# A change to a kernel

A Trainium2 kernel in Tile. Each change is traced through the code before it is run; then its result is given, and at the end why.

## The inputs

From the reference program:

~~~python
kernel_name = 'mk_conv_seq_d2_conv_nhwc512_17ea09'
~~~

The reference program's inputs, by name, type and shape:

~~~text
x: float32 [8, 32, 32, 512]
L0_conv_gn_scale: float32 [512]
L0_conv_gn_bias: float32 [512]
L0_conv_w_qkv: float32 [512, 1536]
L0_conv_b_qkv: float32 [1536]
L0_conv_w_out: float32 [512, 512]
L0_conv_b_out: float32 [512]
L1_conv_ln_g: float32 [512]
L1_conv_ln_b: float32 [512]
L1_conv_wq: float32 [512, 512]
L1_conv_bq: float32 [512]
L1_conv_wv: float32 [512, 512]
L1_conv_bv: float32 [512]
L1_conv_dw_w: float32 [512, 1, 7, 7]
L1_conv_dw_b: float32 [512]
L1_conv_pw_w: float32 [2, 512, 1, 1]
L1_conv_mq_w: float32 [512, 512]
L1_conv_mq_b: float32 [512]
L1_conv_mk_w: float32 [512, 512]
L1_conv_mk_b: float32 [512]
L1_conv_mv_w: float32 [512, 512]
L1_conv_mv_b: float32 [512]
L1_conv_mo_w: float32 [512, 512]
L1_conv_mo_b: float32 [512]
L1_conv_mlp_w: float32 [512, 512]
L1_conv_mlp_b: float32 [512]
~~~

## The kernel

This version passes the check below. Parts that the changes do not touch are left out, as marked.

~~~python
from contextlib import ExitStack
import concourse.bass as bass
import concourse.tile as tile
from concourse import mybir
from concourse.bass import ds, ts
from concourse.masks import make_identity
from concourse._compat import with_exitstack
F32 = mybir.dt.float32
I32 = mybir.dt.int32
AF = mybir.ActivationFunctionType
ALU = mybir.AluOpType
AX = mybir.AxisListType
PSUM = bass.MemoryType.PSUM
DRAM = bass.MemoryType.DRAM
P = 128
B = 8
H = W = 32
S = H * W
C = 512
NC = C // P
NT = S // P
QB = 512
NQB = S // QB
NQT = QB // P
NH = 8
HD = 64
NHP = NH // 2
GRP = 16
G = 16
NS = G * G
KS = 7
SQ = 32
NSQ = P // SQ
PADS = 2
EARLY = 6
PADW = W + 6
PADH = H + 5
class InOrder:
    class Engine:
        def __init__(self, tc, engine):
            self.tc, self.engine = tc, engine
        def __getattr__(self, name):
            op = getattr(self.engine, name)
            def issue(*args, **kwargs):
                return self.tc.keep_in_program_order(op(*args, **kwargs))
            return issue
    def __init__(self, tc):
        self.nc = tc.nc
        for name in ("tensor", "vector", "scalar", "gpsimd", "sync"):
            setattr(self, name, InOrder.Engine(tc, getattr(tc.nc, name)))
    def __getattr__(self, name):
        return getattr(self.nc, name)
class Attention:
    @staticmethod
    def by_blocks(keys):
        return keys.rearrange("p (j q s) -> p s j q", s=NSQ, q=SQ)
    def __init__(self, nc, ident, ps_mm, ps_sc, ps_av, work, dram=None):
        self.nc, self.ident, self.work, self.dram = nc, ident, work, dram
        self.ps_mm, self.ps_sc, self.ps_av = ps_mm, ps_sc, ps_av
        self.av = self.sums = None
    def scores(self, u):
        nc, n = self.nc, u["tiles"]
        nk = 2 * QB // n
        if u["at"] == 0:
            self.sums = self.work.tile([P, NQT, 2], F32, tag="sums", name="sums", bufs=3)
        u["sums"] = self.sums
        sc = [self.ps_sc.tile([P, 2 * QB], F32, tag="sc", name="sc") for _ in range(2)]
# ... lines 68 to 79 left out
        nmax = [self.work.tile([P, NQT], F32, tag="nmax", name="nmax", bufs=6) for _ in range(2)]
# ... lines 81 to 85 left out
        for h in range(2):
            e = self.work.tile([P, 2 * QB], F32, tag="e", name="e", bufs=2)
# ... lines 88 to 94 left out
    def moved(self, u, h):
        nc, shape = self.nc, [P, NSQ, NS // P, NQT, SQ]
        sq = self.work.tile(shape, F32, tag="sq", name="sq", bufs=2)
        nc.vector.transpose(
            sq.rearrange("p s j i q -> p i (s j) q"),
            u["e"][h].rearrange("p (i b q) -> p i b q", i=NQT, q=SQ),
        )
        there = self.dram.tile([P, NSQ, NS // P * QB // NSQ], F32, tag="sq_d", name="sq_d", bufs=4)
        nc.sync.dma_start(there, sq.rearrange("p s j i q -> p s (j i q)"))
        u["et", h] = self.work.tile(shape, F32, tag="et", name="et", bufs=2)
        nc.sync.dma_start(
            u["et", h].rearrange("p r j i q -> p r (j i q)"),
            there.rearrange("(r k) s x -> (k s) r x", r=NSQ),
        )
    def product(self, u):
        self.av = self.ps_av.tile([P, QB], F32, tag="av", name="av")
        av = self.av.rearrange("p (i r q) -> p r i q", i=NQT, q=SQ)
        nkt = NS // P
        for j in range(nkt):
            for h in range(2):
                self.nc.tensor.matmul(
                    av[ds(h * HD, HD)],
                    lhsT=u["v"](j, h),
                    rhs=u["et", h][:, :, j],
                    start=(j == 0),
                    stop=(j == nkt - 1),
                )
    def share(self, sums):
        nc = self.nc
        rs = self.work.tile([P, NQT, 2], F32, tag="rs2", name="rs2", bufs=2)
        nc.vector.reciprocal(rs, sums)
        self.rep = self.work.tile([P, QB], F32, tag="rep", name="rep", bufs=1)
        nc.vector.tensor_copy(
            self.rep.rearrange("p (n d) -> p n d", d=HD),
            rs.rearrange("p i h -> p (i h)").unsqueeze(2).to_broadcast([P, 2 * NQT, HD]),
        )
    def turn(self):
        nc = self.nc
        ps = self.ps_mm.tile([P, QB], F32, tag="mm", name="mm")
        for i in range(NQT):
            nc.tensor.transpose(ps[:, ts(i, P)], self.rep[:, ts(i, P)], self.ident)
        self.inv = self.work.tile([P, QB], F32, tag="inv", name="inv", bufs=1)
        nc.scalar.copy(self.inv, ps)
    def scale(self, out):
        self.nc.vector.tensor_tensor(out, self.av, self.inv, ALU.mult)
class MovedAttention(Attention):
    def push(self, before, after, **u):
# ... lines 142 to 144 left out
        if n == 0:
            self.sq = self.work.tile([P, 2, NSQ, NT, 2, SQ], F32, tag="sq", name="sq")
# ... lines 147 to 154 left out
    def moved(self):
        et = self.work.tile([P, 2, NSQ, NT, 2, SQ], F32, tag="et", name="et")
        for s in range(NSQ):
            for r in range(NSQ):
                self.nc.sync.dma_start(
                    et[ds(s, SQ, NSQ), :, r].rearrange("p h j n q -> p h (j n q)"),
                    self.sq[ts(r, SQ), :, s].rearrange("p h j n q -> p h (j n q)"),
                )
        return et
    def part(self, et, v, half, first):
        if half == 0 and first:
            self.av = self.ps_av.tile([P, QB], F32, tag="av", name="av")
# ... lines 167 to 207 left out
):
# ... lines 209 to 211 left out
    const = ctx.enter_context(tc.tile_pool(name="const", bufs=1))
    dram = ctx.enter_context(tc.tile_pool(name="dram", bufs=1, space=DRAM))
    ps_mm = ctx.enter_context(tc.tile_pool(name="ps_mm", bufs=3, space=PSUM))
    ps_sc = ctx.enter_context(tc.tile_pool(name="ps_sc", bufs=2, space=PSUM))
    ps_av = ctx.enter_context(tc.tile_pool(name="ps_av", bufs=1, space=PSUM))
    ident = const.tile([P, P], F32, tag="ident", name="ident")
    make_identity(nc, ident)
    minus_half = const.tile([P, NC], F32, tag="minus_half", name="minus_half")
    nc.gpsimd.memset(minus_half, -0.5)
    mid = [dram.tile([S, C], F32, tag=f"mid{b}", name=f"mid{b}") for b in range(B)]
    hat_d = [dram.tile([P, NT, C], F32, tag=f"hat{b}", name=f"hat_d{b}") for b in range(B)]
    def mm_tile():
        return ps_mm.tile([P, QB], F32, tag="mm", name="mm")
    def by_chunk(w):
        return w.rearrange("(c p) o -> p c o", p=P)
    def load_w(pool, w, name):
        t = pool.tile([P, NC, w.shape[1]], F32, tag=name, name=name)
        nc.sync.dma_start(t, by_chunk(w))
        return t
    def load_cols(pool, v, name):
        t = pool.tile([P, v.shape[0] // P], F32, tag=name, name=name)
        with nc.allow_non_contiguous_dma(reason="a vector onto partitions"):
            nc.sync.dma_start(t, v.rearrange("(c p) -> p c", p=P))
        return t
    def load_row(pool, v, name):
        t = pool.tile([P, C], F32, tag=name, name=name)
        nc.sync.dma_start(t, v.partition_broadcast(P))
        return t
    def add_cols(dst, w, vec, on_scalar=False):
        n = dst.shape[1]
        ps = mm_tile()
# ... lines 243 to 257 left out
    def add_row(pool, dst, w, vec):
        rep = pool.tile([P, NC, P], F32, tag="rep", name="rep_w", bufs=1)
        nc.vector.tensor_copy(rep, vec.unsqueeze(2).to_broadcast([P, NC, P]))
        ps = mm_tile()
        for c in range(NC):
            nc.tensor.matmul(
                ps, lhsT=rep[:, c, :], rhs=w[:, c, :], start=(c == 0), stop=(c == NC - 1)
            )
        nc.vector.tensor_tensor(dst, ps, dst, ALU.add)
    def rstd(dst, var, eps):
        nc.vector.tensor_scalar(dst, var, eps, None, ALU.add)
        nc.gpsimd.tensor_tensor(dst, dst, minus_half[:, 0 : dst.shape[1]], ALU.pow)
    def project(lhsT, rhs):
        ps = mm_tile()
        out = ps[:, 0 : rhs(0).shape[-1]]
        for c in range(NC):
            nc.tensor.matmul(out, lhsT=lhsT(c), rhs=rhs(c), start=(c == 0), stop=(c == NC - 1))
        return out
    due = []
    def at(place, step):
        due.append((place, len(due), step))
    def run_due(until):
        now = sorted(x for x in due if x[0] < until)
        due[:] = [x for x in due if x[0] >= until]
        for x in now:
            x[2]()
    o_d = [dram.tile([P, NC, NS], F32, tag=f"o{b}", name=f"o_d{b}") for b in range(B)]
    def conv_pad(pad, ps, bq_row, half):
        nc.vector.tensor_tensor(
            pad[:, ds(3 + half * (H // 2), H // 2), ds(3, W)],
            ps.rearrange("p (i j) -> p i j", j=W),
            bq_row.rearrange("p (i j) -> p i j", j=W),
            ALU.add,
        )
    def conv_tap(acc, pad, dww, cb, i, first, part=None):
        u, v = divmod(i, KS)
        tap = dww[:, cb, i : i + 1]
        src = pad[:, ds(u, G, 2), ds(v, G, 2)]
        acc = acc.rearrange("p (i j) -> p i j", j=G)
        if part is not None:
            to = acc if first else part.rearrange("p (i j) -> p i j", j=G)
            nc.scalar.activation(to, src, AF.Copy, scale=tap)
            if not first:
                nc.gpsimd.tensor_tensor(acc, to, acc, ALU.add)
        elif first:
            nc.vector.tensor_scalar(acc, src, tap, None, ALU.mult)
        else:
            nc.vector.scalar_tensor_tensor(acc, src, tap, acc, ALU.mult, ALU.add)
    with ExitStack() as l0:
        wp = l0.enter_context(tc.tile_pool(name="w0", bufs=1))
        work = l0.enter_context(tc.tile_pool(name="work0", bufs=2))
        nc = InOrder(tc)
        NX = 2
        NX_T = 3
        xs = {}
        def load_x(b, t):
            if b < B:
                xs[b, t] = work.tile([P, C], F32, tag="x", name="x", bufs=NX)
                nc.gpsimd.dma_start(xs[b, t], x_tok[b][ts(t, P), :])
        x2 = work.tile([P, NC, QB], F32, tag="xT", name="x2", bufs=NX_T)
        for t in range(NQT):
            xs[0, t] = work.tile([P, C], F32, tag="attT", name="x0", bufs=NQB * NHP)
# ... lines 320 to 322 left out
        wqkv = wp.tile([P, NC, 3 * C], F32, tag="wqkv", name="wqkv")
# ... lines 324 to 330 left out
        def load_weight(w):
            room_w["w"] = work.tile([P, NC, C], F32, tag="w", name="w", bufs=1)
            nc.gpsimd.dma_start(room_w["w"], by_chunk(w))
# ... lines 334 to 337 left out
        gmat = wp.tile([P, P], F32, tag="gmat", name="gmat")
# ... lines 339 to 349 left out
        att = MovedAttention(nc, ident, ps_mm, ps_sc, ps_av, work)
        xTs, qkv = {}, {}
        def norm_steps(b, start, places):
            room = {}
            def turn(t):
                blk, i = divmod(t, NQT)
                if i == 0:
                    xTs[b, blk] = work.tile([P, NC, QB], F32, tag="xT", name="xT", bufs=NX_T)
                if t == 0:
                    room["stats"] = work.tile([P, NC, NT // 2, 6], F32, tag="stats", name="stats", bufs=1)
# ... lines 360 to 367 left out
            def two_tiles(i):
                blk, half = divmod(i, NQT // 2)
                for c in range(NC):
                    nc.vector.bn_stats(
                        room["stats"][:, c, i, :], xTs[b, blk][:, c, ts(half, 2 * P)]
                    )
            def gather():
                mv = room["mv"] = work.tile([P, NC, 2], F32, tag="mv", name="mv")
                stats = room["stats"]
                for c in range(NC):
                    nc.vector.bn_aggr(mv[:, c, :], stats[:, c, :, :].rearrange("p s f -> p (s f)"))
            def means():
                mv = room["mv"]
                ps = mm_tile()
                nc.tensor.matmul(ps[:, 0:NC], lhsT=gmat, rhs=mv[:, :, 0], start=True, stop=True)
                mu = room["mu"] = work.tile([P, NC], F32, tag="mu", name="mu")
                nc.vector.tensor_copy(mu, ps[:, 0:NC])
                dev = room["dev"] = work.tile([P, NC], F32, tag="dev", name="dev")
                nc.vector.tensor_tensor(dev, mv[:, :, 0], mu, ALU.subtract)
                nc.vector.tensor_tensor(dev, dev, dev, ALU.mult)
                nc.vector.tensor_tensor(dev, dev, mv[:, :, 1], ALU.add)
            def deviations():
                ps = mm_tile()
                nc.tensor.matmul(ps[:, 0:NC], lhsT=gmat, rhs=room["dev"], start=True, stop=True)
                room["rs"] = work.tile([P, NC], F32, tag="rs", name="rs")
                rstd(room["rs"], ps[:, 0:NC], 1e-6)
                nc.vector.tensor_tensor(room["rs"], room["rs"], gsc, ALU.mult)
                room["add"] = work.tile([P, NC], F32, tag="nadd", name="nadd")
                nc.vector.tensor_tensor(room["add"], room["mu"], room["rs"], ALU.mult)
                nc.vector.tensor_tensor(room["add"], gbi, room["add"], ALU.subtract)
# ... lines 398 to 418 left out
        def qkv_steps(b, hp, places):
            room = qkv[b, hp] = {}
            def rows(name, w0, bias, blk):
                if name == "q":
                    out = room[name, blk] = work.tile([P, QB], F32, tag=name, name=name, bufs=3)
                elif blk == 0:
                    room[name] = work.tile([P, S], F32, tag=name, name=name)
                xT = xTs[b, blk]
                ps = project(lambda c: wqkv[:, c, ds(w0, P)], lambda c: xT[:, c, :])
                if name == "k":
                    out = room[name].rearrange("p (s j q) -> p s j q", s=NSQ, q=SQ)
                    out, ps = out[:, :, ts(blk, NQT), :], att.by_blocks(ps)
                scale = 1.0 if name == "k" else 1.0 / HD
                nc.scalar.activation(out, ps, AF.Identity, bias=bias, scale=scale)
            def values(t0):
                v = work.tile([P, NQT, P], F32, tag="v", name="v", bufs=3)
# ... lines 435 to 458 left out
        def out_steps(b, attT, places, last=False):
# ... lines 460 to 463 left out
            def row(name, t):
                k = (t if name == "xr" else NT + t) // NQT
                if not last or k >= NX_T:
                    return work.tile([P, C], F32, tag="xr", name=name, bufs=5)
                if k not in rows:
                    rows[k] = work.tile([P, NC, QB], F32, tag="xT", name="rows", bufs=NX_T)
                return rows[k][:, t % NQT, :]
            def fetch(t):
                room[t] = row("xr", t)
                nc.gpsimd.dma_start(room[t], src[:, t, :])
            def add(t):
                nc.gpsimd.tensor_tensor(room[t], room[t], bout, ALU.add)
            def out(t):
                room["ps", t] = project(
                    lambda c: attT[c, t // NQT][:, ts(t % NQT, P)], lambda c: room_w["w"][:, c, :]
                )
            def summed(t):
                xr = room[t]
                nc.vector.tensor_tensor(xr, room["ps", t], xr, ALU.add)
                to_mid.dma_start(dst[:, t, :], xr)
                stats = work.tile([P, 6], F32, tag="stats1", name="stats1", bufs=2)
                mv = room["mv", t] = work.tile([P, 3], F32, tag="mv1", name="mv1", bufs=3)
                nc.vector.bn_stats(stats, xr)
                nc.vector.bn_aggr(mv[:, 0:2], stats)
                rstd(mv[:, 2:3], mv[:, 1:2], 1e-5)
            def norm(t):
                xr, mv = room[t], room["mv", t]
                hat = row("hat", t)
                nc.vector.tensor_scalar(
                    hat, xr, mv[:, 0:1], mv[:, 2:3], ALU.subtract, ALU.mult
                )
                nc.gpsimd.tensor_tensor(hat, hat, lng_row, ALU.mult)
                nc.gpsimd.tensor_tensor(hat, hat, lnb_row, ALU.add)
                to_hat.dma_start(hat_d[b][:, t, :], hat)
            for t in range(NT):
                for place, what in zip(places[t], (fetch, add, out, summed, norm)):
                    at(place, lambda t=t, what=what: what(t))
        def attention_out(attT, hp, qt, n, et, sums, room):
            blk, t = divmod(qt, NQT)
            half = t // 2
            at(n + 0.02, lambda: att.part(et, room["v"], half, True))
            at(n + 1.02, lambda: att.part(et, room["v"], half, False))
            if half == 0:
                return
            def scale():
                t = attT[hp, blk] = work.tile([P, QB], F32, tag="attT", name="attT", bufs=NQB * NHP)
                att.scale(t)
            at(n + 0.9, lambda: att.share(sums))
            at(n + 1.04, att.turn)
            at(n + 1.85, scale)
        def last_places(n, t):
            place = n + (1.1 if t < NQT else 4) + 0.05 * t
            ready = n - 3.5 + 0.1 * t if t < 6 else place - 0.2
            added = ready + 1.3 if t < 6 else place - 0.07
            return ready, added, place, place + 0.001, place + 0.0775
        conv = {}
        def conv_prep():
            conv["bq"] = wp.tile([P, C], F32, tag="bq_x", name="bq_x")
            nc.gpsimd.dma_start(conv["bq"], bq.partition_broadcast(P))
            conv["dww"] = wp.tile([P, NC, KS * KS], F32, tag="dww_x", name="dww_x")
            nc.gpsimd.dma_start(conv["dww"], dw_w.rearrange("(c p) a u v -> p c (a u v)", p=P))
            conv["pad"] = wp.tile([P, PADH, PADW], F32, tag="pad_x", name="pad_x")
            nc.gpsimd.memset(conv["pad"], 0.0)
            conv["part"] = wp.tile([P, 2, NS], F32, tag="part_x", name="part_x")
        def conv_chunk(b, cb, n):
            room = {}
            def operand():
                room["hat"] = work.tile([P, NT, P], F32, tag="hat_x", name="hat_x", bufs=1)
                nc.sync.dma_start(room["hat"], hat_d[b][:, :, ts(cb, P)])
            def fill(par):
                room["ps", par] = project(
                    lambda c: room["hat"][:, par * NC + c, :], lambda c: room_w["w"][:, c, :]
                )
            def fill_end(par):
                conv_pad(conv["pad"], room["ps", par], conv["bq"], par)
            def tap(i, name, part):
                first = name not in room
                if first:
                    room[name] = work.tile([P, NS], F32, tag=name, name=name, bufs=2 if part else 1)
                conv_tap(
                    room[name], conv["pad"], conv["dww"], cb, i, first,
                    conv["part"][:, i % 2, :] if part else None,
                )
            def joined():
                nc.gpsimd.tensor_tensor(room["oa"], room["od"], room["oa"], ALU.add)
                nc.gpsimd.dma_start(o_d[b][:, cb, :], room["oa"])
            loaded, starts, counts, end = conv_plan[cb]
            at(n + loaded, operand)
            for par, place in enumerate(starts):
                at(n + place, lambda par=par: fill(par))
                at(n + int(place) + 0.85 + 0.03 * par, lambda par=par: fill_end(par))
            i = 0
            for unit, by_scalar, by_vector in counts:
                early = by_scalar if unit == end else by_scalar // 2
                for k in range(by_scalar):
                    place = 0.05 + 0.01 * k if k < early else 0.9 + 0.01 * k
                    at(n + unit + place, lambda i=i: tap(i, "oa", True))
                    i += 1
                for k in range(by_vector):
                    place = 0.86 + 0.01 * k if unit != end else 0.1 + 0.01 * k
                    at(n + unit + place, lambda i=i: tap(i, "od", False))
                    i += 1
            assert i == KS * KS
            at(n + end + 0.84, joined)
        conv_plan = [
            (20.5, (24.3, 25.3),
# ... lines 570 to 577 left out
        ]
        per = NHP * NT
        first_places = [
            (-1, -1, 1.3, -1, 0.3, 2.3),
# ... lines 582 to 603 left out
        for b in range(B):
            first = b * per
            for hp in range(1, NHP):
                places = first_places if b == 0 else pair_places
                qkv_steps(b, hp, [first + p for p in places[hp]])
            if b + 1 < B:
                norm_steps(b + 1, first, norm_places)
                qkv_steps(b + 1, 0, [first + per + p for p in pair_places[0]])
            if b > 0:
                chunks = [(b - 2, cb) for cb in range(2, NC)] + [(b - 1, cb) for cb in range(2)]
                if b == 1:
                    at(first + 15.6, lambda: load_weight(wq))
                else:
                    for place, w in ((0.95, w_out), (7.6, wq), (9.95, w_out), (15.6, wq)):
                        at(first + place, lambda w=w: load_weight(w))
                for i, cb in chunks:
                    if 0 <= i < EARLY:
                        conv_chunk(i, cb, first - per * (b - 1 - i))
                if b + 1 == B:
                    at(first + 17.9, lambda: load_weight(w_out))
            for hp in range(NHP):
                for qt in range(NT):
                    n = first + hp * NT + qt
                    if n % per == 0 and b > 0:
                        last, attT = attT, {}
                        out_steps(
                            b - 1, last,
                            [[n + p - 2.4, n + p - 1.4, n + p, int(n + p) + 0.85, n + p + 1.55]
                             for p in out_places],
                        )
                    t = qkv[b, hp]
                    et = att.push(
                        before=lambda n=n: run_due(n + 0.8),
                        after=lambda n=n: run_due(n + 1),
                        tiles=1,
                        at=qt % NQT,
                        q=t["q", qt // NQT][:, ts(qt % NQT, P)],
                        k=t["k"],
                    )
                    if et is not None:
                        attention_out(attT, hp, qt, n + 3, et, att.sums, t)
        out_steps(B - 1, attT, [last_places(B * per, t) for t in range(NT)], last=True)
        run_due(B * per + 100)
    with ExitStack() as l1:
        nc = tc.nc
        def pool(name, bufs=1):
            return l1.enter_context(tc.tile_pool(name=name, bufs=bufs, reuse_waits="tile"))
        first, raw, late, late2, cv, cvhat, wp = (
            pool(n) for n in ("first", "raw", "late", "late2", "cv", "cvhat", "w2")
        )
        work = pool("work1", 2)
        nc = InOrder(tc)
        wq_r = load_w(first, wq, "wq_r")
        wvk = wp.tile([P, NC, C], F32, tag="wvk", name="wvk")
        wvv = wp.tile([P, NC, C], F32, tag="wvv", name="wvv")
        wqq = wp.tile([P, NC, C], F32, tag="wqq", name="wqq")
        bqq, bvk, bvv, bv_c, bq_c, lng, lnb = (
            wp.tile([P, NC], F32, tag=n, name=n)
            for n in ("bqq", "bvk", "bvv", "bv_c", "bq_c", "lng", "lnb")
        )
        dwb = cv.tile([P, NC], F32, tag="dwb", name="dwb")
        dww = cv.tile([P, NC, KS * KS], F32, tag="dww", name="dww")
        pww = cv.tile([P, NC, 2], F32, tag="pww", name="pww")
        def load_small():
            with nc.allow_non_contiguous_dma(reason="small vectors onto partitions"):
                for t, v in (
                    (bvk, mk_b), (bv_c, bv), (bvv, mv_b), (bqq, mq_b), (bq_c, bq), (lng, ln_g),
                    (lnb, ln_b),
                ):
                    nc.sync.dma_start(t, v.rearrange("(c p) -> p c", p=P))
        def load_conv():
            with nc.allow_non_contiguous_dma(reason="small vectors onto partitions"):
                nc.sync.dma_start(dwb, dw_b.rearrange("(c p) -> p c", p=P))
                nc.sync.dma_start(dww, dw_w.rearrange("(c p) a u v -> p c (a u v)", p=P))
                for o in range(2):
                    nc.sync.dma_start(
                        pww[:, :, o], pw_w[o].rearrange("(c p) a b -> p (c a b)", p=P)
                    )
        refs = cv.tile([P, 2, 2], F32, tag="refs", name="refs")
        pid = cv.tile([P, 1], I32, tag="pid", name="pid")
        rc = cv.tile([P, 2], I32, tag="rc", name="rc")
        nc.gpsimd.iota(pid, pattern=[[0, 1]], base=0, channel_multiplier=1)
        nc.vector.tensor_scalar(rc[:, 0:1], pid, 4, None, ALU.logical_shift_right)
        nc.vector.tensor_scalar(rc[:, 1:2], pid, G - 1, None, ALU.bitwise_and)
        for h in range(2):
            nc.vector.tensor_copy(refs[:, h, :], rc)
        nc.vector.tensor_scalar(refs[:, 1, 0:1], refs[:, 1, 0:1], float(P // G), None, ALU.add)
        nc.vector.tensor_scalar(refs, refs, 0.5, 2.0 / G, ALU.add, ALU.mult)
        nc.vector.tensor_scalar(refs, refs, -1.0, None, ALU.add)
        pads = [cv.tile([P, PADH, PADW], F32, tag=f"pad{i}", name=f"pad{i}") for i in range(PADS)]
        for pad in pads:
            nc.gpsimd.memset(pad, 0.0)
        att = Attention(nc, ident, ps_mm, ps_sc, ps_av, work, dram)
        smps = {}
        def prep():
            wT = [work.tile([P, NC, C], F32, tag="attH", name="wT") for _ in range(2)]
            raws = {}
            def fetch(w, name):
                raws[name] = raw.tile([P, NC, C], F32, tag="hat", name="raw", bufs=2)
                nc.sync.dma_start(raws[name], by_chunk(w))
            def turn(w, k, m):
                ps = mm_tile()
                for c in range(NC):
                    nc.tensor.transpose(ps[:, ts(c, P)], w[:, c, ts(m, P)], ident)
                nc.scalar.copy(wT[k][:, m, :], ps)
            def product(dst, k, raw, i):
                ps = project(lambda m: wT[k][:, m, ts(i, P)], lambda m: raw[:, m, :])
                nc.scalar.copy(dst[:, i, :], ps)
            fetch(wv, "wv")
            fetch(mk_w, "mk")
            load_small()
            for m in range(NC):
                turn(wq_r, 0, m)
            for m in range(NC):
                turn(raws["wv"], 1, m)
            fetch(mv_w, "mv")
            for name, k, dst, bias, b_in in (
                ("mk", 1, wvk, bvk, bv_c), ("mv", 1, wvv, bvv, bv_c), ("mq", 0, wqq, bqq, bq_c)
            ):
                for i in range(NC):
                    product(dst, k, raws[name], i)
                    if name == "mq" and i == 0:
                        points(0)
                add_cols(bias, raws[name], b_in, on_scalar=True)
                if name == "mk":
                    fetch(mq_w, "mq")
                if name == "mv":
                    load_late()
        chat, room = {}, {}
        def conv_fetch(b, cb):
            chat[b, cb] = cvhat.tile([P, NT, P], F32, tag="hat", name="hat", bufs=2)
            nc.sync.dma_start(chat[b, cb], hat_d[b][:, :, ts(cb, P)])
        def conv_load(b):
            room[b, "o"] = cv.tile([P, NC, NS], F32, tag="o", name="o")
            nc.sync.dma_start(room[b, "o"], o_d[b][:, :, :])
        def fill(b, cb, par):
            hat = chat[b, cb]
            room["ps"] = project(lambda c: hat[:, par * NC + c, :], lambda c: wq_r[:, c, :])
        def fill_end(cb, par):
            conv_pad(pads[cb % PADS], room["ps"], bq_row, par)
        def tap(b, cb, i):
            if i == 0:
                room["chunk"] = cv.tile([P, NS], F32, tag="chunk", name="chunk", bufs=2)
            conv_tap(room["chunk"], pads[cb % PADS], dww, cb, i, i == 0)
            if i == KS * KS - 1:
                nc.gpsimd.dma_start(o_d[b][:, cb, :], room["chunk"])
        def conv_gelu(b):
            o = room[b, "o"]
            for cb in range(NC):
                nc.scalar.activation(o[:, cb, :], o[:, cb, :], AF.Gelu, bias=dwb[:, cb : cb + 1])
        def offsets(b):
            o = room[b, "o"]
            ps = mm_tile()
            for h in range(2):
                for cb in range(NC):
                    nc.tensor.matmul(
                        ps[:, ts(h, 2)], lhsT=o[:, cb, ts(h, P)], rhs=pww[:, cb, :],
                        start=(cb == 0), stop=(cb == NC - 1),
                    )
            room["th"] = cv.tile([P, 4], F32, tag="th", name="th")
            nc.scalar.activation(room["th"], ps[:, 0:4], AF.Tanh)
        def targets(b):
            room[b, "ii"], room[b, "wt"] = corners(room["th"])
        def gather(b, h):
            for k in range(4):
                row = room["row", k] = cv.tile([P, C], F32, tag="row", name="row", bufs=4)
                nc.gpsimd.indirect_dma_start(
                    out=row,
                    out_offset=None,
                    in_=mid[b][:, :],
                    in_offset=bass.IndirectOffsetOnAxis(ap=room[b, "ii"][:, k, h : h + 1], axis=0),
                )
        def sample(b, h):
            if h == 0:
                smps[b] = cv.tile([P, 2, C], F32, tag="smp", name="smp")
            s = smps[b][:, h, :]
            for k in range(4):
                row, weight = room["row", k], room[b, "wt"][:, k, h : h + 1]
                if k == 0:
                    nc.vector.tensor_scalar(s, row, weight, None, ALU.mult)
                else:
                    nc.vector.scalar_tensor_tensor(s, row, weight, s, ALU.mult, ALU.add)
        def points(b):
            conv_load(b)
            conv_gelu(b)
            offsets(b)
            targets(b)
            for h in range(2):
                gather(b, h)
                sample(b, h)
        def corners(th):
            vt = nc.vector
            def small(name, dt=F32):
                return cv.tile([P, 4], dt, tag=name, name=name)
            co = small("co")
            vt.tensor_tensor(co, th, refs.rearrange("p h o -> p (h o)"), ALU.add)
            vt.tensor_scalar(co, co, 1.0, G / 2.0, ALU.add, ALU.mult)
            vt.tensor_scalar(co, co, 1.0, 0.5 * (W - 1), ALU.add, ALU.mult)
            ci = small("ci", I32)
            vt.tensor_copy(ci, co)
            cf = small("cf")
            vt.tensor_copy(cf, ci)
            up = small("up")
            vt.tensor_tensor(up, cf, co, ALU.is_gt)
            c2 = cv.tile([P, 2, 4], F32, tag="c2", name="c2")
            vt.tensor_tensor(c2[:, 0, :], cf, up, ALU.subtract)
            vt.tensor_scalar(c2[:, 1, :], c2[:, 0, :], 1.0, None, ALU.add)
            w2 = cv.tile([P, 2, 4], F32, tag="w2", name="w2")
            vt.tensor_tensor(w2[:, 1, :], co, c2[:, 0, :], ALU.subtract)
            vt.tensor_scalar(w2[:, 0, :], w2[:, 1, :], -1.0, 1.0, ALU.mult, ALU.add)
            cl = cv.tile([P, 2, 4], F32, tag="cl", name="cl")
            vt.tensor_scalar(cl, c2, 0.0, float(W - 1), ALU.max, ALU.min)
            inside = cv.tile([P, 2, 4], F32, tag="inside", name="inside")
            vt.tensor_tensor(inside, cl, c2, ALU.is_equal)
            vt.tensor_tensor(w2, w2, inside, ALU.mult)
            cl4 = cl.rearrange("p a (h o) -> p a h o", o=2)
            w4 = w2.rearrange("p a (h o) -> p a h o", o=2)
            wt = cv.tile([P, 4, 2], F32, tag="wt", name="wt")
            fi = cv.tile([P, 4, 2], F32, tag="fi", name="fi")
            for k in range(4):
                ax, ay = k % 2, k // 2
                vt.tensor_tensor(wt[:, k, :], w4[:, ax, :, 1], w4[:, ay, :, 0], ALU.mult)
                vt.scalar_tensor_tensor(
                    fi[:, k, :], cl4[:, ay, :, 0], float(W), cl4[:, ax, :, 1], ALU.mult, ALU.add
                )
            ii = cv.tile([P, 4, 2], I32, tag="ii", name="ii")
            vt.tensor_copy(ii, fi)
            return ii, wt
        hat, keys, vals, queries, attH = {}, {}, {}, {}, {}
        def fetch_hat(hi):
            hat[hi] = raw.tile([P, NC, C], F32, tag="hat", name="hat_h", bufs=2)
            nc.sync.dma_start(hat[hi], hat_d[hi // 2][:, ts(hi % 2, NC), :])
        def sampled(b, c, s0, n):
            return smps[b][:, c % 2, ds(2 * s0 + c // 2, n, 2)]
        def key_step(b, hp):
            if hp == 0:
                keys[b] = late.tile([P, NHP, NS], F32, tag="keys", name="keys", bufs=2)
            ps = project(lambda c: wvk[:, c, ts(hp, P)], lambda c: sampled(b, c, 0, NS))
            nc.scalar.activation(
                keys[b][:, hp, :].rearrange("p (s j q) -> p s j q", s=NSQ, q=SQ),
                att.by_blocks(ps), AF.Identity, bias=bvk[:, hp : hp + 1],
            )
        def value_step(b, t):
            if t == 0:
                vals[b] = late2.tile([P, 2, C], F32, tag="vals", name="vals", bufs=2)
            ps = project(lambda c: sampled(b, c, t * P, P), lambda c: wvv[:, c, :])
            nc.scalar.copy(vals[b][:, t, :], ps)
        def query_step(hi, hp):
            q = queries[hi, hp] = work.tile([P, QB], F32, tag="q", name="q")
            ps = project(lambda c: wqq[:, c, ts(hp, P)], lambda c: hat[hi][:, c, :])
            nc.scalar.activation(q, ps, AF.Identity, bias=bqq[:, hp : hp + 1])
        def tmp(name, bufs):
            return work.tile([P, C], F32, tag=name, name=name, bufs=bufs)
        def back_steps(hi, start, step, tail=False):
            b, half = divmod(hi, 2)
            xs = mid[b].rearrange("(t p e) c -> e t p c", e=2, p=P)[half]
            outs = out_tok[b].rearrange("(t p e) c -> e t p c", e=2, p=P)[half]
            xr, z, zn, zT, res = {}, {}, {}, {}, {}
            def fetch(t):
                xr[t] = tmp("xr", 4)
                nc.sync.dma_start(xr[t], xs[t])
            def add(t):
                nc.gpsimd.tensor_tensor(xr[t], xr[t], bo_row, ALU.add)
            def joined(t):
                ps = project(lambda c: attH[hi][:, c, ts(t, P)], lambda c: wo[:, c, :])
                z[t] = tmp("z", 5)
                nc.vector.tensor_tensor(z[t], ps, xr[t], ALU.add)
                stats = work.tile([P, 6], F32, tag="stats", name="stats")
                mv = xr["mv", t] = work.tile([P, 3], F32, tag="mv", name="mv")
                nc.vector.bn_stats(stats, z[t])
                nc.vector.bn_aggr(mv[:, 0:2], stats)
                rstd(mv[:, 2:3], mv[:, 1:2], 1e-5)
            def norm(t):
                zn[t], mv = tmp("zn", 2), xr["mv", t]
                nc.vector.tensor_scalar(
                    zn[t], z[t], mv[:, 0:1], mv[:, 2:3], ALU.subtract, ALU.mult
                )
            def turned(t):
                ps = mm_tile()
                for c in range(NC):
                    nc.tensor.transpose(ps[:, ts(c, P)], zn[t][:, ts(c, P)], ident)
                zT[t] = tmp("zT", 2)
                nc.scalar.copy(zT[t], ps)
            def mlp(t):
                res["ps", t] = project(lambda c: zT[t][:, ts(c, P)], lambda c: wm[:, c, :])
            def biased(t):
                res[t] = tmp("res", 3)
                nc.vector.tensor_tensor(res[t], res["ps", t], bm_row, ALU.add)
            def gelu(t):
                nc.scalar.activation(res[t], res[t], AF.Gelu)
            def end(t):
                nc.gpsimd.tensor_tensor(res[t], res[t], z[t], ALU.add)
                nc.gpsimd.dma_start(outs[t], res[t])
            for t in range(NC):
                n, pair = start + step * t, start + step * (t - t % 2)
                places = (pair - 0.7, pair - 0.5), (n + 0.12, n + 0.47), (n + 0.6, n + 0.72, n + 0.95)
                if tail:
                    places = (n - 0.7, n - 0.6), (n, n + 0.01), (n + 0.11, n + 0.12, n + 0.125)
                steps = (fetch, add), (joined, norm), (turned, mlp, biased)
                for place, what in zip(sum(places, ()), sum(steps, ())):
                    at(place, lambda t=t, what=what: what(t))
                if t % 2 == 1:
                    for what, after in ((gelu, 0.96), (end, 0.97)):
                        for i in (t - 1, t):
                            at(n + (0.13 if tail else after), lambda i=i, what=what: what(i))
        def unit_steps(n):
            hi, hp = divmod(n, NHP)
            b = hi // 2
            u = dict(tiles=NQT, at=0, v=lambda j, h: vals[b][:, j, ds((2 * hp + h) * HD, HD)])
            def scores():
                u["q"], u["k"] = queries.pop((hi, hp)), keys[b][:, hp, :]
                u["e"] = att.scores(u)
            def scale():
                if hp == 0:
                    attH[hi] = work.tile([P, NHP, QB], F32, tag="attH", name="attH")
                att.scale(attH[hi][:, hp, :])
            at(n, scores)
            at(n + 0.11, lambda: att.moved(u, 0))
            at(n + 0.13, lambda: att.moved(u, 1))
            at(n + 0.54, lambda: att.share(u["sums"]))
            at(n + 0.62, att.turn)
            at(n + 1.09, lambda: att.product(u))
            at(n + 1.1, scale)
            if n + 1 < 2 * B * NHP:
                at(n + 0.17, lambda: query_step(*divmod(n + 1, NHP)))
        def conv_counts():
            taps = (B - EARLY) * NC * KS * KS
            return [0, 0] + [9] * (taps // 9) + [taps % 9]
        def conv_places():
            places = []
            for n, count in enumerate(conv_counts()):
                for j in range(count):
                    x = j / count
                    x = 0.26 + 0.2 * x / 0.45 if x < 0.45 else 0.57 + 0.36 * (x - 0.45) / 0.55
                    places.append(n + x)
            taps = KS * KS
            return [places[i : i + taps] for i in range(0, len(places), taps)]
        def conv_steps():
            chunks, filled = conv_places(), -2
            for k, places in enumerate(chunks):
                b, cb = EARLY + k // NC, k % NC
                free = max(filled, chunks[k - PADS][-1] if k >= PADS else filled)
                slots = [n + 0.49 for n in range(60) if free < n + 0.49 < places[0] - 0.05]
                slots = (slots[:2] if k < PADS else slots[-2:]) if len(slots) > 1 else [slots[0], slots[0] + 0.26]
                filled = slots[1]
                at(slots[0] - 1.8, lambda b=b, cb=cb: conv_fetch(b, cb))
                for par, place in enumerate(slots):
                    at(place, lambda b=b, cb=cb, par=par: fill(b, cb, par))
                    at(place + 0.04, lambda cb=cb, par=par: fill_end(cb, par))
                for i, place in enumerate(places):
                    at(place, lambda b=b, cb=cb, i=i: tap(b, cb, i))
        def point_steps(b):
            last = 2 * NHP * b - NHP
            at(last - 1.5, lambda: conv_load(b))
            at(last - 0.035, lambda: conv_gelu(b))
            at(last + 0.535, lambda: offsets(b))
            at(last + 0.75, lambda: targets(b))
            for h, (p0, p1) in enumerate(((0.8, 1.3), (1.31, 1.7))):
                at(last + p0, lambda h=h: gather(b, h))
                at(last + p1, lambda h=h: sample(b, h))
            first = 2 * NHP * b
            for hp, place in enumerate((-1.82, -1.81, 0.48, 2.18)):
                at(max(first + place, last + 2.18), lambda hp=hp: key_step(b, hp))
            for t, place in enumerate((-0.82, 0.11)):
                at(first + place, lambda t=t: value_step(b, t))
        def load_late():
            nonlocal bq_row, wo, wm, bo_row, bm_row
            bq_row = load_row(wp, bq, "bq_row")
            wo = load_w(late2, mo_w, "wo")
            wm = load_w(late2, mlp_w, "wm")
            bo_row = load_row(late, mo_b, "bo_row")
            bm_row = load_row(late2, mlp_b, "bm_row")
            load_conv()
        def rows():
            add_row(work, bo_row, wo, bvv)
            add_row(work, bm_row, wm, lnb)
        def scaled():
            for c in range(NC):
                nc.vector.tensor_scalar(wm[:, c, :], wm[:, c, :], lng[:, c : c + 1], None, ALU.mult)
        bq_row = wo = wm = bo_row = bm_row = None
        prep()
        fetch_hat(0)
        fetch_hat(1)
        for hp in range(NHP):
            key_step(0, hp)
        for t in range(2):
            value_step(0, t)
        query_step(0, 0)
        at(0.2, rows)
        at(0.21, scaled)
        for n in range(2 * B * NHP):
            unit_steps(n)
        conv_steps()
        for b in range(1, B):
            point_steps(b)
        for hi in range(2 * B):
            if hi > 1:
                at(NHP * (hi - 1) - 1, lambda hi=hi: fetch_hat(hi))
            if hi + 1 < 2 * B:
                back_steps(hi, NHP * (hi + 1), 1)
            else:
                back_steps(hi, NHP * (hi + 1) + 0.2, 0.1, tail=True)
        run_due(float("inf"))
_INS = [
    "x", "L0_conv_gn_scale", "L0_conv_gn_bias", "L0_conv_w_qkv", "L0_conv_b_qkv", "L0_conv_w_out",
    "L0_conv_b_out", "L1_conv_ln_g", "L1_conv_ln_b", "L1_conv_wq", "L1_conv_bq", "L1_conv_wv",
    "L1_conv_bv", "L1_conv_dw_w", "L1_conv_dw_b", "L1_conv_pw_w", "L1_conv_mq_w", "L1_conv_mq_b",
    "L1_conv_mk_w", "L1_conv_mk_b", "L1_conv_mv_w", "L1_conv_mv_b", "L1_conv_mo_w",
    "L1_conv_mo_b", "L1_conv_mlp_w", "L1_conv_mlp_b",
]
_OUTS = [((B, H, W, C), "float32")]
def kernel(**inputs):
# ... lines 1016 to 1022 left out
    for name in _INS:
        a = _np.ascontiguousarray(inputs[name])
        arrays[f"in_{name}_dram"] = a
        args.append(nc.dram_tensor(f"in_{name}_dram", a.shape, _mybir.dt.from_np(a.dtype), kind="ExternalInput").ap())
    for i, (shape, dtype) in enumerate(_OUTS):
        dt = _mybir.dt.from_np(_np.dtype(dtype))
        args.append(nc.dram_tensor(f"out_{i}_dram", shape, dt, kind="ExternalOutput").ap())
    with _tile.TileContext(nc) as tc:
        attention_then_deformable_attention(tc, *args)
    r = _run(nc, [arrays], core_ids=[0])
    return r.results[0]["out_0_dram"]
~~~

## The check

Each version is built for the chip and then run in the instruction-level simulator with its race detector on. The run must end, and the outputs must be finite and agree with the reference within bounds. A version can fail by a data race, a semaphore race, a deadlock, NaN or inf, wrong values, a read of memory that it has not written, or a refusal by the build. The simulator fills memory that was never written with NaN and refuses most reads of bytes that still belong to an earlier tile. Tile gives a tile its slot at its first write; tiles of one tag take their slots in the order in which the code first writes them, while other ready work may be reordered; a deadlock over slots is found when the kernel is built.

## Change 1, to the kernel above

~~~diff
--- before.py
+++ after.py
@@ -693,6 +693,7 @@
         pads = [cv.tile([P, PADH, PADW], F32, tag=f"pad{i}", name=f"pad{i}") for i in range(PADS)]
         for pad in pads:
             nc.gpsimd.memset(pad, 0.0)
+        parts = cv.tile([P, 2, NS], F32, tag="parts", name="parts")
         att = Attention(nc, ident, ps_mm, ps_sc, ps_av, work, dram)
         smps = {}
         def prep():
@@ -739,14 +740,16 @@
         def fill(b, cb, par):
             hat = chat[b, cb]
             room["ps"] = project(lambda c: hat[:, par * NC + c, :], lambda c: wq_r[:, c, :])
-        def fill_end(cb, par):
-            conv_pad(pads[cb % PADS], room["ps"], bq_row, par)
-        def tap(b, cb, i):
+        def fill_end(lane, par):
+            conv_pad(pads[lane], room["ps"], bq_row, par)
+        def tap(b, cb, i, lane):
             if i == 0:
-                room["chunk"] = cv.tile([P, NS], F32, tag="chunk", name="chunk", bufs=2)
-            conv_tap(room["chunk"], pads[cb % PADS], dww, cb, i, i == 0)
+                room["chunk", lane] = cv.tile([P, NS], F32, tag="chunk", name="chunk", bufs=PADS)
+            chunk = room["chunk", lane]
+            part = parts[:, i % 2, :] if lane else None
+            conv_tap(chunk, pads[lane], dww, cb, i, i == 0, part)
             if i == KS * KS - 1:
-                nc.gpsimd.dma_start(o_d[b][:, cb, :], room["chunk"])
+                nc.gpsimd.dma_start(o_d[b][:, cb, :], chunk)
         def conv_gelu(b):
             o = room[b, "o"]
             for cb in range(NC):
@@ -754,14 +757,16 @@
         def offsets(b):
             o = room[b, "o"]
             ps = mm_tile()
+            for cb in range(NC):
+                nc.tensor.matmul(
+                    ps[0:2, 0:NS], lhsT=pww[:, cb, :], rhs=o[:, cb, :],
+                    start=(cb == 0), stop=(cb == NC - 1),
+                )
+            th = cv.tile([2, NS], F32, tag="th", name="th")
+            nc.scalar.activation(th, ps[0:2, 0:NS], AF.Tanh)
+            room["th"] = mm_tile()[:, 0:4]
             for h in range(2):
-                for cb in range(NC):
-                    nc.tensor.matmul(
-                        ps[:, ts(h, 2)], lhsT=o[:, cb, ts(h, P)], rhs=pww[:, cb, :],
-                        start=(cb == 0), stop=(cb == NC - 1),
-                    )
-            room["th"] = cv.tile([P, 4], F32, tag="th", name="th")
-            nc.scalar.activation(room["th"], ps[:, 0:4], AF.Tanh)
+                nc.tensor.transpose(room["th"][:, ts(h, 2)], th[:, ts(h, P)], ident[0:2, 0:2])
         def targets(b):
             room[b, "ii"], room[b, "wt"] = corners(room["th"])
         def gather(b, h):
@@ -866,7 +871,7 @@
                 nc.gpsimd.tensor_tensor(xr[t], xr[t], bo_row, ALU.add)
             def joined(t):
                 ps = project(lambda c: attH[hi][:, c, ts(t, P)], lambda c: wo[:, c, :])
-                z[t] = tmp("z", 5)
+                z[t] = tmp("z", 4)
                 nc.vector.tensor_tensor(z[t], ps, xr[t], ALU.add)
                 stats = work.tile([P, 6], F32, tag="stats", name="stats")
                 mv = xr["mv", t] = work.tile([P, 3], F32, tag="mv", name="mv")
@@ -892,20 +897,21 @@
             def gelu(t):
                 nc.scalar.activation(res[t], res[t], AF.Gelu)
             def end(t):
-                nc.gpsimd.tensor_tensor(res[t], res[t], z[t], ALU.add)
-                nc.gpsimd.dma_start(outs[t], res[t])
+                (nc.vector if tail else nc.gpsimd).tensor_tensor(res[t], res[t], z[t], ALU.add)
+                (nc.sync if tail else nc.gpsimd).dma_start(outs[t], res[t])
             for t in range(NC):
                 n, pair = start + step * t, start + step * (t - t % 2)
-                places = (pair - 0.7, pair - 0.5), (n + 0.12, n + 0.47), (n + 0.6, n + 0.72, n + 0.95)
+                places = (pair - 0.7, pair - 0.5), (n + 0.05, n + 0.13), (n + 0.6, n + 0.72, n + 0.95)
                 if tail:
-                    places = (n - 0.7, n - 0.6), (n, n + 0.01), (n + 0.11, n + 0.12, n + 0.125)
+                    turn = n + 0.15 + 0.005 * (t > 0)
+                    places = (n - 0.7, n - 0.6), (n, n + 0.01), (turn, n + 0.25, n + 0.26)
                 steps = (fetch, add), (joined, norm), (turned, mlp, biased)
                 for place, what in zip(sum(places, ()), sum(steps, ())):
                     at(place, lambda t=t, what=what: what(t))
-                if t % 2 == 1:
-                    for what, after in ((gelu, 0.96), (end, 0.97)):
-                        for i in (t - 1, t):
-                            at(n + (0.13 if tail else after), lambda i=i, what=what: what(i))
+                ends = [t - 1, t] if t % 2 and not tail else [t] if tail else []
+                for what, after in ((gelu, 0.96), (end, 0.97)):
+                    for i in ends:
+                        at(n + (after - 0.69 if tail else after), lambda i=i, what=what: what(i))
         def unit_steps(n):
             hi, hp = divmod(n, NHP)
             b = hi // 2
@@ -918,53 +924,51 @@
                     attH[hi] = work.tile([P, NHP, QB], F32, tag="attH", name="attH")
                 att.scale(attH[hi][:, hp, :])
             at(n, scores)
-            at(n + 0.11, lambda: att.moved(u, 0))
-            at(n + 0.13, lambda: att.moved(u, 1))
-            at(n + 0.54, lambda: att.share(u["sums"]))
+            at(n + 0.12, lambda: att.moved(u, 0))
+            at(n + 0.14, lambda: att.moved(u, 1))
+            at(n + 0.2, lambda: att.share(u["sums"]))
             at(n + 0.62, att.turn)
-            at(n + 1.09, lambda: att.product(u))
-            at(n + 1.1, scale)
-            if n + 1 < 2 * B * NHP:
+            last = n + 1 == 2 * B * NHP
+            at(n + (1.9 if last else 1.15), lambda: att.product(u))
+            at(n + (1.905 if last else 1.155), scale)
+            if not last:
                 at(n + 0.17, lambda: query_step(*divmod(n + 1, NHP)))
-        def conv_counts():
-            taps = (B - EARLY) * NC * KS * KS
-            return [0, 0] + [9] * (taps // 9) + [taps % 9]
-        def conv_places():
-            places = []
-            for n, count in enumerate(conv_counts()):
-                for j in range(count):
-                    x = j / count
-                    x = 0.26 + 0.2 * x / 0.45 if x < 0.45 else 0.57 + 0.36 * (x - 0.45) / 0.55
-                    places.append(n + x)
-            taps = KS * KS
-            return [places[i : i + taps] for i in range(0, len(places), taps)]
         def conv_steps():
-            chunks, filled = conv_places(), -2
-            for k, places in enumerate(chunks):
-                b, cb = EARLY + k // NC, k % NC
-                free = max(filled, chunks[k - PADS][-1] if k >= PADS else filled)
-                slots = [n + 0.49 for n in range(60) if free < n + 0.49 < places[0] - 0.05]
-                slots = (slots[:2] if k < PADS else slots[-2:]) if len(slots) > 1 else [slots[0], slots[0] + 0.26]
-                filled = slots[1]
-                at(slots[0] - 1.8, lambda b=b, cb=cb: conv_fetch(b, cb))
-                for par, place in enumerate(slots):
-                    at(place, lambda b=b, cb=cb, par=par: fill(b, cb, par))
-                    at(place + 0.04, lambda cb=cb, par=par: fill_end(cb, par))
-                for i, place in enumerate(places):
-                    at(place, lambda b=b, cb=cb, i=i: tap(b, cb, i))
+            for lane, chunks in enumerate(((0, 3, 6), (1, 2, 4, 5, 7))):
+                unit, left, free = 3, 0, 0.3
+                for k in chunks:
+                    b, cb = EARLY + k // NC, k % NC
+                    fills = [n + 0.49 for n in range(60) if n + 0.49 > free][:2]
+                    at(fills[0] - 1.8, lambda b=b, cb=cb: conv_fetch(b, cb))
+                    for par, place in enumerate(fills):
+                        at(place, lambda b=b, cb=cb, par=par: fill(b, cb, par))
+                        at(place + 0.04, lambda lane=lane, par=par: fill_end(lane, par))
+                    unit = int(fills[1]) + 1
+                    i = 0
+                    while i < KS * KS:
+                        points = unit % (2 * NHP) in range(NHP, NHP + 3)
+                        count = 6 if lane else 2 if points else 4
+                        for j in range(count):
+                            if i == KS * KS:
+                                break
+                            place = 0.156 + 0.002 * j if lane else 0.25 + 0.01 * j
+                            at(unit + place, lambda b=b, cb=cb, i=i, lane=lane: tap(b, cb, i, lane))
+                            free = unit + place
+                            i += 1
+                        unit += 1
         def point_steps(b):
             last = 2 * NHP * b - NHP
             at(last - 1.5, lambda: conv_load(b))
             at(last - 0.035, lambda: conv_gelu(b))
             at(last + 0.535, lambda: offsets(b))
             at(last + 0.75, lambda: targets(b))
-            for h, (p0, p1) in enumerate(((0.8, 1.3), (1.31, 1.7))):
+            for h, (p0, p1) in enumerate(((0.8, 1.22), (1.23, 2.22))):
                 at(last + p0, lambda h=h: gather(b, h))
                 at(last + p1, lambda h=h: sample(b, h))
             first = 2 * NHP * b
-            for hp, place in enumerate((-1.82, -1.81, 0.48, 2.18)):
-                at(max(first + place, last + 2.18), lambda hp=hp: key_step(b, hp))
-            for t, place in enumerate((-0.82, 0.11)):
+            for hp, place in enumerate((-0.82, -0.815, 0.185, 1.18)):
+                at(first + place, lambda hp=hp: key_step(b, hp))
+            for t, place in enumerate((-0.81, 0.18)):
                 at(first + place, lambda t=t: value_step(b, t))
         def load_late():
             nonlocal bq_row, wo, wm, bo_row, bm_row
@@ -1000,9 +1004,9 @@
             if hi > 1:
                 at(NHP * (hi - 1) - 1, lambda hi=hi: fetch_hat(hi))
             if hi + 1 < 2 * B:
-                back_steps(hi, NHP * (hi + 1), 1)
+                back_steps(hi, NHP * (hi + 1) + 1, 1)
             else:
-                back_steps(hi, NHP * (hi + 1) + 0.2, 0.1, tail=True)
+                back_steps(hi, NHP * (hi + 1) + 1, 0.1, tail=True)
         run_due(float("inf"))
 _INS = [
     "x", "L0_conv_gn_scale", "L0_conv_gn_bias", "L0_conv_w_qkv", "L0_conv_b_qkv", "L0_conv_w_out",
~~~

### Trace

1. Hunks in order.
- `parts` [P,2,NS] is added to `cv`: 2048 bytes a partition.
- `fill_end` and `tap` take `lane`. `chunk` keeps 2 slots; lane 1 uses ScalarE and GpSimd through `parts`.
- `offsets`: one matmul group into `ps[0:2, 0:NS]`, an SBUF `th` [2,NS], two transposes into a second `mm` tile that becomes `room["th"]`.
- `z` goes from 5 slots to 4.
- `end` changes engines in the tail; the places of `joined`, `norm` and the tail steps move.
- `unit_steps`: `moved`, `share`, `product` and `scale` move.
- `conv_steps` has two lanes, touching `cvhat` "hat" (2 slots), `pads`, `room["ps"]` and `o_d`.
- `point_steps`: new places.
- `back_steps` starts one unit later (0.8 in the tail).

2. `conv_steps` by hand. `unit = int(fills[1]) + 1`; `points` holds for unit%8 in 4, 5, 6.
- Lane 0, k=0: free 0.3, fills 0.49 and 1.49, taps from unit 2. Counts for units 2..9 are 4,4,2,2,2,4,4,4 (26); units 10..16 add 4,4,2,2,2,4,4 (48); tap 48 is at 17.25.
- k=3: fills 17.49, 18.49, fetch 15.69. Units 19..27 give 4,2,2,2,4,4,4,4,4 (30); 28..30 reach 36; 31..33 reach 48; last tap at 34.25.
- k=6 (b=7, cb=2): fills 34.49, 35.49, fetch 32.69. Units 36..38 give 6, 39..43 reach 26, 44..46 reach 32, 47..50 reach 48; last tap at 51.25.
- Lane 1 takes eight units of 6 taps plus one. k=1: fills 0.49, 1.49, last tap 10.156. k=2: fills 10.49, 11.49, last 20.156. k=4: 20.49, 21.49, last 30.156. k=5: 30.49, 31.49, last 40.156. k=7: 40.49, 41.49, last 50.156.

3. Is `o_d` complete at `conv_load`? `last = 8b - 4`. For b=6 the load is at 42.5 and chunks 0..3 end by 34.25. For b=7 it is at 50.5, but k=6 stores `o_d[7][:, 2, :]` only at 51.25: `if i == KS * KS - 1: nc.gpsimd.dma_start(o_d[b][:, cb, :], chunk)`. The first layer writes only `0 <= i < EARLY`, so b=7 is not covered there. `nc.sync.dma_start(room[b, "o"], o_d[b][:, :, :])` at 50.5 is therefore traced before the only write of chunk 2; Tile orders the store after the load. The load reads DRAM never written.

4. Recount of k=6, since the margin is one unit. Units 36,37,38 are 4,5,6 mod 8: 2 each. Units 39..43 are 7,0,1,2,3: 20, total 26. Units 44,45,46: 32. Units 47..50: 48, taps 0..47. Tap 48 falls at 51.25, after 50.5. The count stands.

5. Does `room["ps"]` survive two lanes filling together? k=0 and k=1 share places 0.49 and 1.49. `sorted` orders by place, then by `len(due)`, so the trace is `fill(6,0,0)`, `fill(6,1,0)` at 0.49, then `fill_end(0,0)`, `fill_end(1,0)` at 0.53. The key `"ps"` has no lane, so both `conv_pad` calls read chunk 1's projection. `pads[0]` holds chunk 1's data for cb=0, again at 1.53. This gives finite wrong values for b=6. No other fills coincide: 17/18 and 34/35 against 10/11, 20/21, 30/31, 40/41.

6. The first projection tile of each such pair is written and never read. Its release depends only on its matmuls, so the slot frees. Does `mm` (3 slots) run out? At 0.49 two tiles are written, the second read at 0.53; the next, `att.turn`, is at 0.62. No cycle arises.

7. Are late weights loaded? The fetches at -1.31 sort first in `run_due`, after `prep`, which ran `load_late`, so `bq_row` and `dww` exist. "hat" has 2 slots: k=0 and k=1 are last read at 1.49; the k=2 fetch is at 8.69, k=3 at 15.69, k=4 at 18.69, k=5 at 28.69, k=6 at 32.69, k=7 at 38.69. At most two are live.

8. `chunk` slots. k=2 first writes at 12.156 while k=0 is live and k=1 ended at 10.156. k=3 starts at 19.25 after k=0 ended. One chunk per lane is live, if any freed slot is taken. Under strict rotation k=2 would take k=0's slot: its ScalarE write at 12.156 waits on VectorE taps through 17.25, which sit behind VectorE work needing later ScalarE work, a deadlock. Allocation is described as from a free pool, but how `reuse_waits="tile"` picks is not visible, so this stays a possible risk only.

9. `parts`: `conv_tap` writes `to` by `nc.scalar.activation` before `nc.gpsimd.tensor_tensor(acc, to, acc, ...)` reads it; all operands are in SBUF.

10. `offsets`. `lhsT=pww[:, cb, :]` is [128,2], the output [2,256] fp32 within one bank, `start` on cb=0. The transposes take `th[:, ts(h, P)]` [2,128] with `ident[0:2, 0:2]` and give [128,2], layout (h o), matching `refs`. `corners` reads it on VectorE beside one SBUF input, which is legal. The tile is held from last+0.535 to last+0.75; in between come `turned` (0.6), `att.turn` (0.62) and `mlp` (0.72). The first two are freed by their ScalarE copies, so the held tile plus `mlp` fit in 3 slots. For b=0, `points(0)` calls `targets` at once.

11. `z` with 4 slots. z0 is written at s+0.05; z0, z1 end at s+1.97; z2, z3 end at s+3.97; the next block starts at s+4.05. At most two are live. Tail: start 65, `joined` at 65.0..65.3, ends at n+0.28; the previous block ended at 64.97. Four slots suffice.

12. `share`, `turn`, `scale`. `rep` is written at n+0.2 and read at n+0.62; `inv` is written at n+0.62 and read at n+1.155, before n+1.62. The last unit, 63, scales at 64.905, before the tail at 65. `attH[hi]` is complete at 4hi+4.155, first read at 4hi+5.05 and last read at 4hi+8.05; `attH[hi+2]` is first written at 4hi+9.155. Two slots hold.

13. Points. Gathers and samples alternate: 0.8, 1.22, 1.23, 2.22. `smps[b]` is complete at first-1.78, before keys at first-0.82. Keys for hp=1,2,3 come at -0.815, 0.185, 1.18, ahead of scores at 1, 2, 3. `vals` t=1 at first+0.18 precedes `product` at first+1.15. Tail `mm` tiles: `mlp(0)` 65.25 is read at 65.26, and `turned(1)` is at 65.255; three slots cover them.

14. The bodies of `scores` and `add_cols` are partly left out. The SBUF total cannot be formed; growth is 2048+1024 bytes less one 2048-byte `z` slot and the old `th`.

15. Weighing. The swapped projection of step 5 is certain but finite, and shows only at the final comparison. The load of step 3 is certain and is met during the run. It reads `o_d[7][:, 2, :]` before any write. The NaN fill passes through Gelu, the matmul and Tanh into indices and `wt` for b=7; the clamp in `cl` may keep the indices in range while `wt` stays NaN. The first event is either a refusal of the unwritten read or the NaN. This DRAM tile has no earlier owner, and its other three chunks are written, so the NaN fill is the likelier report. The forecast is NaN, with an unwritten-read report second and the slot deadlock of step 8 third.

Verdict before the run: it produces NaN or inf (chance of passing: 2 in 100).

### Result

The version produced NaN or inf.

~~~text
NonfiniteError: o_d7_99 has 32768 nan elements, 25%
~~~

## Trying a fix

Step 3 found it: `o_d7_99` is `o_d[7]`, and the 32768 NaN elements, 25%, are chunk cb=2, [P, NS], loaded at 50.5 before its store at 51.25. Step 5's unkeyed `room["ps"]` is a second fault, mended alongside.

~~~diff
--- before.py
+++ after.py
@@ -738,9 +738,9 @@
             room[b, "o"] = cv.tile([P, NC, NS], F32, tag="o", name="o")
             nc.sync.dma_start(room[b, "o"], o_d[b][:, :, :])
-        def fill(b, cb, par):
+        def fill(b, cb, par, lane):
             hat = chat[b, cb]
-            room["ps"] = project(lambda c: hat[:, par * NC + c, :], lambda c: wq_r[:, c, :])
+            room["ps", lane] = project(lambda c: hat[:, par * NC + c, :], lambda c: wq_r[:, c, :])
         def fill_end(lane, par):
-            conv_pad(pads[lane], room["ps"], bq_row, par)
+            conv_pad(pads[lane], room["ps", lane], bq_row, par)
         def tap(b, cb, i, lane):
             if i == 0:
@@ -942,5 +942,5 @@
                     at(fills[0] - 1.8, lambda b=b, cb=cb: conv_fetch(b, cb))
                     for par, place in enumerate(fills):
-                        at(place, lambda b=b, cb=cb, par=par: fill(b, cb, par))
+                        at(place, lambda b=b, cb=cb, par=par, lane=lane: fill(b, cb, par, lane))
                         at(place + 0.04, lambda lane=lane, par=par: fill_end(lane, par))
                     unit = int(fills[1]) + 1
@@ -959,5 +959,5 @@
         def point_steps(b):
             last = 2 * NHP * b - NHP
-            at(last - 1.5, lambda: conv_load(b))
+            at(last - 0.7, lambda: conv_load(b))
             at(last - 0.035, lambda: conv_gelu(b))
             at(last + 0.535, lambda: offsets(b))
~~~

The load for b=7 moves to 51.3, after the store at 51.25 and before `conv_gelu` at 51.965. Lane keys give each pad its own projection; two `mm` tiles are then held from 0.49 to 0.53 and from 1.49 to 1.53, within three slots. Tap counts, `chunk` order and SBUF space do not change, and the failing version was already built. The remaining risk is a wrong value or race that the NaN hid. Chance of passing: 88 in 100.

The patched version passed the check.

The run confirms that the load at 51.3 now follows the store at 51.25, and that the values agree; the patched version was not run on a chip. The patch cures the fault. The run did not test the lane key alone, so that hunk rests on the code. Given up is load lead: 0.665 of a unit before `conv_gelu`, against 1.465, for every b from 1. Raising lane 0's `count` by one would also bring the store of chunk 2 before the load at 50.5.

## Why change 1 failed

The rule comes from the code: `run_due` traces steps in sorted place order, so a load placed before a store does not wait for it. In the original kernel the same load was safe: 392 taps at 9 per unit from unit 2 ended in unit 45.

A chip would be harmed: the load would take stale DRAM bytes into the offsets for b=7.

The trace in hindsight. Step 3 decided it, and the recount in step 4 holds.

Step 8 is false in "k=2 would take k=0's slot": k=1 writes first (2.156, k=0 at 2.25), so rotation gives k=2 the slot of k=1; the clash would be k=5 at 32.156 against k=3, live until 34.25. That step rested on a guess about the allocator. The patched version keeps every tap place and passed, which settles that doubt, the `mm` counts and the SBUF total of step 14.

Step 15 followed the NaN into `wt`, but the message names `o_d7` itself; its choice of NaN over a refused read was a guess the result confirms. Step 5 holds by the code, but no run showed it alone.

To carry over. When a change re-times steps that are traced in sorted place order, compute the place of the last store into each DRAM tile and compare it with the place of its load, for the last batch above all. Check also that, while lanes share one dictionary key, no lane's fill falls between another lane's fill and its `fill_end`.
